# A change to a kernel

A Trainium2 kernel in Tile for eight cores. Each change is traced through the code before it is run; then its result is given, and at the end why.

## The inputs

From the reference program:

~~~python
kernel_name = 'mk_macaron_d1_jaxref_r8_658e68'
_drawn_inputs = setup_float32
def setup_float32(seed: int=0):
    np.random.seed(seed)
    _w = jnp.asarray
    def _L0_attn_setup():
        import jax, jax.numpy as jnp
        import numpy as np
        D_MODEL = 128
        N_HEADS = 16
        HEAD_DIM = D_MODEL // N_HEADS
        SCALE = HEAD_DIM ** (-0.5)
        def apply_rotary(x):
            seq_len = x.shape[-2]
            freqs = 10000.0 ** (jnp.arange(0, HEAD_DIM, 2.0, dtype=jnp.float32) / HEAD_DIM)
            t = jnp.arange(seq_len, dtype=jnp.float32)
            angles = t[:, None] * freqs[None, :]
            sin = jnp.sin(angles)[None, None]
            cos = jnp.cos(angles)[None, None]
            x1, x2 = (x[..., ::2], x[..., 1::2])
            return jnp.concatenate([x1 * cos - x2 * sin, x2 * cos + x1 * sin], axis=-1)
        key = jax.random.key(0)
        ks = jax.random.split(key, 5)
        B, T = (2, 256)
        std = D_MODEL ** (-0.5)
        return {'x': jax.random.normal(ks[0], (B, T, D_MODEL), dtype=jnp.float32), 'qkv_w': jax.random.normal(ks[1], (D_MODEL, 3 * D_MODEL), dtype=jnp.float32) * std, 'qkv_b': jnp.zeros((3 * D_MODEL,), dtype=jnp.float32), 'out_w': jax.random.normal(ks[2], (D_MODEL, D_MODEL), dtype=jnp.float32) * std, 'out_b': jnp.zeros((D_MODEL,), dtype=jnp.float32)}
    _L0_attn_in = _L0_attn_setup()
    def _L0_ffn_setup():
        import jax, jax.numpy as jnp
        import numpy as np
        B, T, C = (4, 256, 128)
        E, F, K = (8, 256, 2)
        key = jax.random.key(0)
        k0, k1, k2, k3 = jax.random.split(key, 4)
        s = lambda d: 1.0 / np.sqrt(d)
        x = jax.random.normal(k0, (B, T, C), dtype=jnp.float32)
        Wr = jax.random.normal(k1, (E, C), dtype=jnp.float32) * s(C)
        W1 = jax.random.normal(k2, (E, 2 * F, C), dtype=jnp.float32) * s(C)
        W2 = jax.random.normal(k3, (E, C, F), dtype=jnp.float32) * s(F)
        return {'x': x, 'Wr': Wr, 'W1': W1, 'W2': W2}
    _L0_ffn_in = _L0_ffn_setup()
    _d = {'L0_attn_x': _L0_attn_in['x'], 'L0_attn_qkv_w': _L0_attn_in['qkv_w'], 'L0_attn_qkv_b': _L0_attn_in['qkv_b'], 'L0_attn_out_w': _L0_attn_in['out_w'], 'L0_attn_out_b': _L0_attn_in['out_b'], 'L0_ffn_Wr': _L0_ffn_in['Wr'], 'L0_ffn_W1': _L0_ffn_in['W1'], 'L0_ffn_W2': _L0_ffn_in['W2']}
    _x0 = _d['L0_attn_x']
    _d['L0_attn_x'] = jax.random.normal(jax.random.fold_in(jax.random.key(0), 1), (4, 1024, 128), dtype=_x0.dtype)
    del _x0
    return _d
def setup_float32(seed=0):
    import zlib
    import numpy as np
    out = dict(_drawn_inputs(seed))
    spreads = {'L0_attn_qkv_b': (0.0, 0.1), 'L0_attn_out_b': (0.0, 0.1)}
    factors = {}
    for name, (base, spread) in spreads.items():
        noise = np.random.default_rng([zlib.crc32(name.encode()), seed]).standard_normal(out[name].shape)
        drawn = base * np.exp(spread * noise) if base else spread * noise
        out[name] = jnp.asarray(drawn.astype(out[name].dtype))
    for name, factor in factors.items():
        out[name] = (out[name] * factor).astype(out[name].dtype)
    return out
def setup_inputs():
    return {k: jnp.asarray(v).astype(jnp.bfloat16) for k, v in setup_float32(0).items()}
~~~

## The kernel

This version passes the check below. Parts that the changes do not touch are left out, as marked.

~~~python
from contextlib import ExitStack
import numpy as np
import ml_dtypes
import concourse.bass as bass
import concourse.tile as tile
from concourse import mybir
from concourse.mybir import EngineType
from concourse.libnrt import (
    TRN2_NUM_CORES_PER_NODE,
    PhysicalAddress,
    get_dma_mask_from_physical,
    logical_to_physical_core_id,
)
from concourse.kernels.custom_comms.operand import DstId, remote_transfer
AF = mybir.ActivationFunctionType
ALU = mybir.AluOpType
BF = mybir.dt.bfloat16
F32 = mybir.dt.float32
I32 = mybir.dt.int32
NODE = TRN2_NUM_CORES_PER_NODE
GROUP = [list(range(8))]
SCALE = 8.0 ** -0.5
SAFE = 64.0
def input_shard_spec():
    return {"L0_attn_x": (("core_a", "core_b"), "hbm", None)}
def host_consts():
    f32 = np.float32
    freqs = np.array([1.0, 10.0, 100.0, 1000.0], f32)
    t = np.arange(1024, dtype=f32)
    ang = (t[:, None] * freqs[None, :]).astype(f32).astype(np.float64)
    cos, sin = np.cos(ang), np.sin(ang)
    tab = np.zeros((2, 128, 2, 512), f32)
    for half in range(2):
        tok = half * 512 + (4 * np.arange(128)[None, :] + np.arange(4)[:, None]).reshape(-1)
        for p in range(128):
            s, i = (p % 8) // 4, p % 4
            tab[half, p, 0] = cos[tok, i]
            tab[half, p, 1] = sin[tok, i] * (-1.0 if s == 0 else 1.0)
    ident = np.eye(128).astype(ml_dtypes.bfloat16)
    mask = np.zeros((128, 16), f32)
    for p in range(128):
        mask[p, p // 8] = 1.0
    return tab, ident, mask
def phys_of(arm, rank):
    first = arm.logical - arm.logical % 8
    return logical_to_physical_core_id(first + rank, arm.node_id_4, trn_type="TRN2")
def kernel(tc, ins, outs):
    nc = tc.nc
    out = outs[0]
    x = ins["L0_attn_x"]
    qkv_w, qkv_b = ins["L0_attn_qkv_w"], ins["L0_attn_qkv_b"]
    out_w, out_b = ins["L0_attn_out_w"], ins["L0_attn_out_b"]
    wr, w1, w2 = ins["L0_ffn_Wr"], ins["L0_ffn_W1"], ins["L0_ffn_W2"]
    tab_np, ident_np, mask_np = host_consts()
    tab_d = nc.inline_tensor(tab_np, name="ropetab")
    ident_d = nc.inline_tensor(ident_np, name="ident")
    mask_d = nc.inline_tensor(mask_np, name="hmask")
    pid = nc.sync.partition_id()
    same = all(
        logical_to_physical_core_id(k, 0, trn_type="TRN2") == logical_to_physical_core_id(k, 1, trn_type="TRN2")
        for k in range(NODE)
    )
    n_arms = NODE if same else 4 * NODE
    QG = [(0, 0), (0, 1), (1, 0), (1, 1)]
    OG = [(0, 1), (1, 2), (3, 1)]
    with ExitStack() as st:
        cp = st.enter_context(tc.sbuf_pool(name="const", bufs=1))
        wp = st.enter_context(tc.sbuf_pool(name="work", bufs=2))
        cur = {}
        last_sil = []
        def psum_phase(a, b):
            if "st" in cur:
                cur["st"].close()
            cur["st"] = ExitStack()
            for tags in (a, b):
                pool = cur["st"].enter_context(tc.psum_pool(name="ps", bufs=1, reuse_waits="tile"))
                for tag, bufs in tags.items():
                    cur[tag] = (pool, bufs)
            cur["map"] = {}
            for tags in (a, b):
                for tag, bufs in tags.items():
                    if tag in "gc":
                        cur[tag][0].tile([128, 512], F32, name=tag, bufs=bufs)
        def slot(tag, shape, dt):
            tag = cur["map"].get(tag, tag)
            pool, bufs = cur[tag]
            return pool.tile(shape, dt, name=tag, bufs=bufs)
        def order(after, before):
            tc.add_manual_dep(
                after.ins, before.ins.name, mybir.DependencyInfo(mybir.DependencyClass.NoSync, mybir.DependencyReason.DATA)
            )
        def drain(gen):
            while True:
                try:
                    next(gen)
                except StopIteration as end:
                    return end.value
        yp = st.enter_context(tc.psum_pool(name="yp", bufs=1, reuse_waits="tile"))
        psum_phase({"g": 2, "c": 2}, {"v": 2})
        xb = cp.tile([128, 4, 128], BF, name="xb")
        nc.sync.dma_start(out=xb[:], in_=x[0].rearrange("(p t) c -> p t c", t=4))
        ident = cp.tile([128, 128], BF, name="ident")
        nc.scalar.dma_start(out=ident[:], in_=ident_d[:, :])
        wrn = cp.tile([8, 128], BF, name="wrn")
        nc.scalar.dma_start(out=wrn[:], in_=wr[:, :])
        w1T = [cp.tile([128, 2, 2, 2, 128], BF, name=f"w1T{k}") for k in range(4)]
        w2T = [cp.tile([128, 8, 128], BF, name=f"w2T{b}") for b in range(2)]
        w1f = w1.rearrange("e f c -> (e f) c")
        w2f = w2.rearrange("e c f -> (e c) f")
        def load_w1(k):
            nc.sync.dma_start_transpose(
                out=w1T[k][:].rearrange("p e v b f -> p (e v b f)"), in_=w1f[k * 1024 : (k + 1) * 1024, :]
            )
        def load_w2(b):
            nc.sync.dma_start_transpose(out=w2T[b][:].rearrange("p e c -> p (e c)"), in_=w2f[:, b * 128 : (b + 1) * 128])
        load_w1(0)
        load_w1(1)
        load_w1(2)
        load_w1(3)
        load_w2(0)
        load_w2(1)
        Qm = [cp.tile([128, 16, 256], BF, name=f"Qm{g}") for g in range(2)]
        for g in range(2):
            nc.gpsimd.memset(Qm[g][:].bitcast(F32), 0.0)
        wqkv = cp.tile([128, 384], BF, name="wqkv")
        nc.gpsimd.dma_start(out=wqkv[:], in_=qkv_w[:, :])
        brow = cp.tile([1, 512], BF, name="brow")
        nc.gpsimd.dma_start(out=brow[:, 0:384], in_=qkv_b[None, :])
        nc.gpsimd.dma_start(out=brow[:, 384:512], in_=out_b[None, :])
        tab = cp.tile([128, 2, 512], F32, name="tab")
        nc.sync.dma_start(out=tab[:], in_=tab_d[bass.ds(pid % 2, 1), :, :, :].rearrange("o p a n -> p (o a) n"))
        bvc = cp.tile([128, 1], BF, name="bvc")
        nc.sync.dma_start(out=bvc[:], in_=qkv_b[256:384].rearrange("(p o) -> p o", o=1))
        hmask = cp.tile([128, 16], F32, name="hmask")
        nc.gpsimd.dma_start(out=hmask[:], in_=mask_d[:, :])
        wo = cp.tile([128, 128], BF, name="wo")
        nc.gpsimd.dma_start(out=wo[:], in_=out_w[:, :])
        def w1s(e, v, b):
            return w1T[e // 2][:, e % 2, v, b, :]
        def w2s(e, b):
            return w2T[b][:, e, :]
        epst = cp.tile([128, 1], F32, name="epst")
        nc.vector.memset(epst[:], 1e-5)
        mhalf = cp.tile([128, 4], F32, name="mhalf")
        nc.vector.memset(mhalf[:], -0.5)
        onec = cp.tile([128, 1], BF, name="onec")
        nc.vector.memset(onec[:], 1.0)
        ones = cp.tile([1, 128], BF, name="ones")
        nc.vector.memset(ones[:], 1.0)
        zeros = cp.tile([128, 512], BF, name="zeros")
        nc.vector.memset(zeros[:], 0.0)
        wrT = cp.tile([128, 8], BF, name="wrT")
        x1 = [cp.tile([128, 2, 128], F32, name=f"x1_{g}") for g in range(2)]
        x2 = [cp.tile([128, 1, 128], F32, name=f"x2_{q}") for q in range(4)]
        res = [cp.tile([128, nt, 128], BF, name=f"res{o}") for o, (_, nt) in enumerate(OG)]
        gath = [cp.tile([128, 8, nt * 128], BF, name=f"gath{o}") for o, (_, nt) in enumerate(OG)]
        KT = [[cp.tile([128, 256], BF, name=f"KT{s}{g}") for g in range(2)] for s in range(2)]
        VA = [[cp.tile([128, 2, 16, 9], BF, name=f"VA{s}{g}") for g in range(2)] for s in range(2)]
        o_n = [cp.tile([128, 1, 128], BF, name=f"o_n{q}") for q in range(4)]
        for g in range(2):
            nc.gpsimd.memset(VA[0][g][:], 1.0)
        identq = cp.tile([128, 2, 128], BF, name="identq")
        def warm(k, tag, after=None, n=256):
            w = yp.tile([128, n], F32, name=tag)
            for _ in range(k):
                mm = nc.tensor.matmul(w[:], lhsT=zeros[:, 0:128], rhs=zeros[:, 0:n], start=True, stop=True)
                if after is not None:
                    order(mm, after)
            return mm
        def act_table(func, after):
            d = wp.tile([1, 1], F32, name="dummy")
            cur["table"] = nc.scalar.activation(d[:], after, func)
            return cur["table"]
        def rsqrt(var, nt, how, table=AF.Silu, after=None):
            r = wp.tile([128, nt], F32, name="rs_r")
            if how == "act":
                cur["sqrt"] = sq = nc.scalar.activation(r[:], var, AF.Sqrt, bias=epst[:], scale=1.0)
                if after is not None:
                    order(sq, after)
                act_table(table, r[0:1, 0:1])
                r2 = wp.tile([128, nt], F32, name="rs_r2")
                nc.vector.reciprocal(out=r2[:], in_=r[:])
                return r2
            cur["pow"] = nc.gpsimd.tensor_tensor(out=r[:], in0=var, in1=mhalf[:, 0:nt], op=ALU.pow)
            return r
        stats_pow = []
        for i in range(6):
            st_ = cp.tile([128, 2, 9], F32, name=f"stats_pow{i}")
            nc.gpsimd.memset(st_[:, :, 6:8], 0.0)
            nc.gpsimd.memset(st_[:, :, 8:9], 128e-5)
            stats_pow.append(st_)
        def layernorm_T(*args, **kw):
            return drain(layernorm_gen(*args, **kw))
        def layernorm_gen(src, nt, name, how, table=AF.Silu, after=None, keep=None):
            eps_stats = how == "pow"
            stats = stats_pow.pop(0) if eps_stats else wp.tile([128, nt, 6], F32, name="stats")
            width = 9 if eps_stats else 6
            mv = wp.tile([128, nt, 2], F32, name="mv")
            for t in range(nt):
                nc.vector.bn_stats(out=stats[:, t, 0:6], in_=src(t))
            for t in range(nt):
                cur["var"] = nc.vector.bn_aggr(out=mv[:, t, :], in_=stats[:, t, 0:width])
            r = rsqrt(mv[:, :, 1], nt, how, table, after)
            yield
            yield
            if nt == 1:
                yield
            if keep is not None:
                yield
            outs_ = []
            w = min(nt, 2)
            for g in range(nt // w):
                xn = wp.tile([128, w, 128], BF, name="xn")
                pt = slot("c", [128, w * 128], BF)
                for i in range(w):
                    t = w * g + i
                    cur["xn"] = nc.vector.tensor_scalar(
                        out=xn[:, i, :], in0=src(t), scalar1=mv[:, t, 0:1], scalar2=r[:, t : t + 1],
                        op0=ALU.subtract, op1=ALU.mult,
                    )
                    tr = nc.tensor.transpose(pt[:, i * 128 : (i + 1) * 128], xn[:, i, :], ident[:])
                    cur["firsttr" if i == 0 else "tr"] = tr
                    cur["tr3"] = tr
                    if "score" in cur:
                        order(tr, cur["score"])
                xnT = keep or wp.tile([128, w * 128], BF, name=f"xnT{name}", bufs=2)
                cur["xnT"] = nc.vector.tensor_copy(out=xnT[:], in_=pt[:])
                outs_.append(xnT)
            return outs_
        def router(xnTs, nt, dtype=BF):
            lg = slot("c", [128, nt, 8], F32)
            for t in range(nt):
                cur["lg"] = nc.tensor.matmul(
                    lg[:, t, :], lhsT=xnTs[t // 2][:, (t % 2) * 128 : (t % 2) * 128 + 128], rhs=wrT[:], start=True, stop=True
                )
            if "score" in cur:
                order(cur["lg"], cur["score"])
            top = wp.tile([128, nt, 8], F32, name="top")
            for t in range(nt):
                nc.vector.max(out=top[:, t, :], in_=lg[:, t, :])
            ssum = wp.tile([128, nt], F32, name="ssum")
            nc.vector.tensor_add(out=ssum[:], in0=top[:, :, 0], in1=top[:, :, 1])
            th = wp.tile([128, nt, 8], F32, name="th")
            nc.vector.scalar_tensor_tensor(
                out=th[:], in0=lg[:], scalar=2.0, in1=ssum[:, :, None].to_broadcast([128, nt, 8]),
                op0=ALU.mult, op1=ALU.subtract,
            )
            cur["tanh"] = nc.scalar.activation(th[:], th[:], AF.Tanh, scale=0.5)
            mask = wp.tile([128, nt, 8], F32, name="mask")
            if dtype == BF:
                nc.vector.tensor_tensor(out=mask[:], in0=lg[:], in1=top[:, :, 1:2].to_broadcast([128, nt, 8]), op=ALU.is_ge)
            else:
                cur["mask"] = nc.vector.tensor_scalar(
                    out=mask[:, 0], in0=lg[:, 0], scalar1=top[:, 0, 1:2], scalar2=0.25, op0=ALU.is_ge, op1=ALU.mult
                )
            rw = wp.tile([128, nt, 8], dtype, name="rw" if dtype == BF else "rwf", bufs=3)
            cur["rw"] = nc.vector.scalar_tensor_tensor(out=rw[:], in0=th[:], scalar=1.0, in1=mask[:], op0=ALU.add, op1=ALU.mult)
            if dtype == F32:
                cur["rwf"] = cur["rw"]
                rb = wp.tile([128, nt, 8], BF, name="rwb16")
                cur["rw"] = nc.vector.scalar_tensor_tensor(out=rb[:], in0=th[:], scalar=1.0, in1=mask[:], op0=ALU.add, op1=ALU.mult)
                return rw, rb
            return rw
        def start_y(nt, resid, ytag):
            n = nt * 128
            y = yp.tile([128, nt, 128], F32, name=ytag)
            if resid is not None:
                cur["ystart"] = nc.tensor.matmul(y[:], lhsT=ident[:], rhs=resid, start=True, stop=False, skip_group_check=True)
            else:
                cur["ystart"] = nc.tensor.matmul(
                    y[:].rearrange("p t c -> p (t c)"), lhsT=zeros[:, 0:128], rhs=zeros[:, 0:n], start=True, stop=False,
                    skip_group_check=True,
                )
            return y
        def scale_x(xnT, nt, rw, native, path, rtag, k, name="xs", after=None, keep=None):
            n = nt * 128
            epk = 512 // n
            xs = keep or wp.tile([128, epk, n], BF, name=f"{name}{k}")
# ... lines 279 to 291 left out
            else:
                rws = wp.tile([128, epk, n], BF, name="rws", bufs=4)
                cp_ = nc.scalar.copy(out=rws[:], in_=rwb[:])
                if after is not None and k > 0:
                    order(cp_, cur["sqrt"])
# ... lines 297 to 299 left out
        def gate_group(xnT, nt, g, name, after=None, tag="g"):
            epg, n = 2 // nt, nt * 128
            gp = slot(tag, [128, epg, 2, n], F32)
            for i in range(epg):
                for b in range(2):
                    cur["gate"] = mm = nc.tensor.matmul(
                        gp[:, i, b, :], lhsT=w1s(epg * g + i, 1, b), rhs=xnT[:], start=True, stop=True
                    )
                    if after is not None:
                        order(mm, after)
            sil = wp.tile([128, epg, 2, n], BF, name=f"{name}{g}", bufs=1)
            last_sil.append(nc.scalar.activation(sil[:], gp[:], AF.Silu))
            return sil
        def val_group(xs, nt, g, sil, path, spare=None, after=None):
            epg, n = 2 // nt, nt * 128
            epk = 4 // nt
            vp = yp.tile([128, epg, 2, n], F32, name=spare) if spare == "y" else slot(spare or "v", [128, epg, 2, n], F32)
            for i in range(epg):
                e = epg * g + i
                for b in range(2):
                    cur["val"] = nc.tensor.matmul(vp[:, i, b, :], lhsT=w1s(e, 0, b), rhs=xs[e // epk][:, e % epk, :], start=True, stop=True)
                    if after is not None:
                        order(cur["val"], after)
            act = wp.tile([128, epg, 2, n], BF, name="actg", bufs=8)
            if path == "dve":
                cur["act"] = nc.vector.tensor_mul(out=act[:], in0=vp[:], in1=sil[:])
            else:
                vs = wp.tile([128, epg, 2, n], BF, name="vs", bufs=8)
                cur["vs"] = nc.scalar.copy(out=vs[:], in_=vp[:])
                eng = nc.gpsimd if path == "pool" else nc.vector
                cur["act"] = eng.tensor_mul(out=act[:], in0=vs[:], in1=sil[:])
            return act
        def down_group(y, nt, g, act, last=False, after=None):
            epg = 2 // nt
            for i in range(epg):
                e = epg * g + i
                for b in range(2):
                    for t in range(nt):
                        cur["down"] = nc.tensor.matmul(
                            y[:, t, :], lhsT=act[:, i, b, t * 128 : (t + 1) * 128], rhs=w2s(e, b),
                            start=False, stop=(last and b == 1), skip_group_check=True,
                        )
                        if after is not None:
                            order(cur["down"], after)
        def ffn_units(xnT, nt, xs, y):
            n = nt * 128
            epk = 512 // n
            def hidden(e, bs):
# ... lines 348 to 353 left out
                act = wp.tile([128, nb, n], BF, name="act", bufs=4)
                sil = wp.tile([128, nb, n], BF, name="sil", bufs=4)
                tg = wp.tile([128, nb, n], F32, name="tg", bufs=4)
# ... lines 357 to 360 left out
            def down(e, bs, act):
                for i, b in enumerate(bs):
                    for t in range(nt):
                        nc.tensor.matmul(
                            y[:, t, :], lhsT=act[:, i, t * 128 : (t + 1) * 128], rhs=w2s(e, b),
                            start=False, stop=(e == 7 and b == 1), skip_group_check=True,
                        )
# ... lines 368 to 390 left out
        wab = cp.tile([128, 2, 2, 16, 2, 4], BF, name="wab")
        bab = cp.tile([128, 4], F32, name="bab")
        browp = cp.tile([1, 2, 2, 16, 2, 4], BF, name="browp")
        def prep_qkv():
            for j in range(2):
                src = wqkv[:, 128 * j : 128 * j + 128].rearrange("c (h i s) -> c h s i", i=4, s=2)
                nc.gpsimd.tensor_copy(out=wab[:, j, 0], in_=src)
                for s in range(2):
                    nc.gpsimd.tensor_copy(out=wab[:, j, 1, :, s, :], in_=src[:, :, 1 - s, :])
        def prep_brow(after):
            for j in range(2):
                src = brow[:, 128 * j : 128 * j + 128].rearrange("c (h i s) -> c h s i", i=4, s=2)
                order(nc.gpsimd.tensor_copy(out=browp[:, j, 0], in_=src), after)
                for s in range(2):
                    order(nc.gpsimd.tensor_copy(out=browp[:, j, 1, :, s, :], in_=src[:, :, 1 - s, :]), after)
        def prep_bias():
            pb = slot("c", [128, 4], F32)
            for j in range(4):
                mm = nc.tensor.matmul(
                    pb[:, j : j + 1], lhsT=browp[:, j // 2, j % 2].rearrange("c h s i -> c (h s i)"), rhs=ones[0:1, 0:1],
                    start=True, stop=True,
                )
                order(mm, pe["last"])
            return nc.vector.tensor_copy(out=bab[:], in_=pb[:])
        bb = cp.tile([128, 128], F32, name="bb")
        def prep_out_bias():
            pb = slot("c", [128, 128], F32)
            for k, (lhsT, rhs) in enumerate([(bvc[:].to_broadcast([128, 128]), wo[:]), (ones[:], brow[:, 384:512])]):
                mm = nc.tensor.matmul(pb[:], lhsT=lhsT, rhs=rhs, start=(k == 0), stop=(k == 1))
                order(mm, pe["last"])
            cur["bb"] = nc.scalar.copy(out=bb[:], in_=pb[:])
        def residual(grp, y):
            cur["x1"] = nc.vector.tensor_tensor(
                out=x1[grp][:], in0=y[:], in1=bb[:, None, :].to_broadcast([128, 2, 128]), op=ALU.add
            )
        qrs = [cp.tile([128, 256], BF, name=f"qr{g}") for g in range(2)]
        def mask_q(grp, heads):
            for h in heads:
                cur["masked"] = nc.vector.tensor_scalar(
                    out=Qm[grp][:, h, :], in0=qrs[grp][:], scalar1=hmask[:, h : h + 1], scalar2=None, op0=ALU.mult
                )
        def spread_q(grp, heads):
            for h in heads:
                nc.sync.dma_start(out=Qm[grp][8 * h : 8 * h + 8, h, :], in_=qrs[grp][8 * h : 8 * h + 8, :])
        def qkv(grp, y):
# ... lines 436 to 444 left out
            def values():
                vps = slot("c", [128, 2, 128], F32)
                for t in range(2):
                    cur["vmm"] = nc.tensor.matmul(
                        vps[:, t, :], lhsT=layer[:, t * 128 : (t + 1) * 128], rhs=wqkv[:, 256:384], start=True, stop=True
                    )
                copy = nc.scalar.copy if grp == 0 else nc.vector.tensor_copy
                cur["va"] = copy(out=VA[0][grp][:, :, :, 0:8], in_=vps[:].rearrange("p t (h d) -> p t h d", d=8))
            for j in (1, 0):
                pp = slot("c", [128, 2, 256], F32)
# ... lines 455 to 459 left out
                for k in range(2):
                    tt = wp.tile([128, 256], F32, name=f"ab{k}")
# ... lines 462 to 507 left out
        def collect(grps):
            return tc.collective(
                replica_groups=GROUP, shared_outs=[gath[o][:] for o in grps], sems=len(grps), alternate_barrier_sems=True
            )
        def gather(cc, grp, sem):
            gt = gath[grp]
            for arm in tc.SwitchCoreId([mybir.EngineType.Pool], n=n_arms):
                r = arm.logical % 8
                dst = phys_of(arm, 0)
                pa = PhysicalAddress.from_phys(dst)
                mask = get_dma_mask_from_physical(arm.pa.phys, dst)
                bits = [b for b in range(16) if mask >> b & 1]
                use = sum(1 << b for b in bits[:8])
                cc.remote_dma_fused([
                    remote_transfer(
                        dst_ids=[DstId(rid=pa.rid, pnc=pa.pnc)], dma_engine_mask=use, remote_sem=sem.sem,
                        src=res[grp][:].rearrange("p t c -> p (t c)"), dst=gt[:, r, :],
                    )
                ])
                if r == 0:
                    cc.wait_inc(sem, 64, acquire=[gt[:]])
        accs = {}
        def start_acc(q, nt):
            acc = yp.tile([128, nt, 16, 9], F32, name="a")
            mm = nc.tensor.matmul(
                acc[:].rearrange("p q h d -> p (q h d)"), lhsT=zeros[:, 0:128], rhs=zeros[:, 0 : nt * 144],
                start=True, stop=False, skip_group_check=True,
            )
            order(mm, cur["score"])
            for t in range(nt):
                accs[q + t] = (acc, t)
        def attn_chunks(q, nt, blocks):
            return [(q, nt, kts, h, 8 // len(kts) // nt, last) for (kts, last) in blocks for h in range(0, 16, 8 // len(kts) // nt)]
        def scores(ch):
            q, nt, kts, h, nh, last = ch
            grp, t0 = QG[q]
            n = nt * 128
            sp = slot("s", [128, len(kts), nh, n], F32)
            for k, (s, kg, kt) in enumerate(kts):
                cur["score"] = nc.tensor.matmul(
                    sp[:, k, :, :], lhsT=KT[s][kg][:, kt * 128 : kt * 128 + 128],
                    rhs=Qm[grp][:, h : h + nh, t0 * 128 : t0 * 128 + n], start=True, stop=True,
                )
            return sp
        def expo(sp):
            p = wp.tile([128, 1024], BF, name="p", bufs=4)
            cur["exp"] = nc.scalar.activation(p[:], sp[:].rearrange("p k i n -> p (k i n)"), AF.Exp, scale=SCALE)
            return p
        def pv(ch, p):
            q, nt, kts, h0, nh, last = ch
            for i in range(nh):
                h = h0 + i
                for k, (s, kg, kt) in enumerate(kts):
                    for qt in range(nt):
                        c = ((nh * k + i) * nt + qt) * 128
                        cur["pv"] = nc.tensor.matmul(
                            accs[q + qt][0][:, accs[q + qt][1], h, :], lhsT=p[:, c : c + 128],
                            rhs=VA[s][kg][:, kt, h, :], start=False, stop=(last and k == len(kts) - 1), skip_group_check=True,
                        )
        normed = set()
        def normalise(q):
            normed.add(q)
            acc, t = accs[q]
            a = acc[:, t]
            rc = wp.tile([128, 16], F32, name="rc")
            nc.vector.reciprocal(out=rc[:], in_=a[:, :, 8])
            last = nc.vector.tensor_mul(
                out=o_n[q][:].rearrange("p q (h d) -> p (q h) d", d=8), in0=a[:, :, 0:8],
                in1=rc[:, :, None].to_broadcast([128, 16, 8]),
            )
            return last
# ... lines 579 to 592 left out
        def out_proj(q):
            drain(out_proj_gen(q))
        def out_proj_gen(q):
# ... lines 596 to 601 left out
            oT = wp.tile([128, nt * 128], BF, name="oT")
# ... lines 603 to 613 left out
        xnT_keep = {q: cp.tile([128, 128], BF, name=f"xnT_keep{q}") for q in (1, 2)}
        xs_keep = {q: [cp.tile([128, 4, 128], BF, name=f"xs_keep{q}{k}") for k in range(2)] for q in (1, 2)}
        vs_keep = {q: [cp.tile([128, 2, 2, 128], BF, name=f"vs_keep{q}{g}") for g in range(4)] for q in (1, 2)}
        x2_keep = cp.tile([128, 2, 128], F32, name="x2_keep")
        ident32 = cp.tile([128, 128], F32, name="ident32")
# ... lines 619 to 649 left out
        def back(q, ytag, ys):
            box = []
            yield from front_half(q, False, box)
            while q > len(done):
                yield
            yield from ffn_bg(box[0], 1, box[1], ytag, ys)
        def add_res(o, q, y, t=0):
            return nc.vector.tensor_add(out=res[o][:, t : t + 1, :], in0=y, in1=x2[q][:])
        flag = cp.tile([1, 1], I32, name="flag")
        def check_scores():
            bd = cp.tile([128, 16, 8], BF, name="bd")
            first = nc.vector.tensor_copy(out=bd[:], in_=hmask[:, :, None].to_broadcast([128, 16, 8]))
            order(first, cur["qr"])
            am = cp.tile([128, 6], F32, name="am")
# ... lines 664 to 669 left out
            mx = cp.tile([128, 2], F32, name="mx")
            nc.vector.tensor_reduce(out=mx[:, 0:1], in_=am[:, 0:4], axis=mybir.AxisListType.X, op=ALU.max)
            nc.vector.tensor_reduce(out=mx[:, 1:2], in_=am[:, 4:6], axis=mybir.AxisListType.X, op=ALU.max)
            sq = cp.tile([128, 2], BF, name="sq")
# ... lines 674 to 677 left out
            nr = cp.tile([128, 2], F32, name="nr")
            nc.vector.tensor_copy(out=nr[:], in_=nrm[:])
            ok = cp.tile([128, 1], BF, name="ok")
# ... lines 681 to 688 left out
        o_max = [cp.tile([128, 32, 8], BF, name=f"o_max{g}") for g in range(2)]
        def attention_with_max():
            keys = [(s_, kg) for s_ in range(2) for kg in range(2)]
            for g in range(2):
                qv = Qm[g][:].rearrange("p h (t n) -> p (h t) n", t=2)
                with tc.For_i(0, 32) as i:
# ... lines 695 to 697 left out
                    m2 = wp.tile([128, 2], F32, name="half_max")
# ... lines 699 to 702 left out
                    m = wp.tile([128, 1], F32, name="row_max")
                    nc.vector.tensor_reduce(out=m[:], in_=m2[:], axis=mybir.AxisListType.X, op=ALU.max)
                    nm = wp.tile([128, 1], F32, name="neg_max")
                    nc.vector.tensor_scalar(out=nm[:], in0=m[:], scalar1=-SCALE, scalar2=None, op0=ALU.mult)
                    p = wp.tile([128, 2, 512], BF, name="p_max")
# ... lines 708 to 713 left out
                    pT = wp.tile([128, 1024], BF, name="pT")
                    nc.vector.tensor_copy(out=pT[:], in_=pt[:])
                    acc = yp.tile([128, 9], F32, name="y")
# ... lines 717 to 723 left out
                    rc = wp.tile([128, 1], F32, name="rc_max")
# ... lines 725 to 730 left out
        def guard(ss):
            nc.gpsimd.tensor_copy(out=ident32[:], in_=ident[:])
            safe = nc.values_load(flag[0:1, 0:1], engines=engines, min_val=0, max_val=128)
            with tc.If(safe < 128, preferred_fallthrough_block=False):
                attention_with_max()
                for g in range(2):
                    for t in range(2):
                        oc = wp.tile([128, 128], BF, name="oc")
# ... lines 739 to 744 left out
                        oT = wp.tile([128, 128], BF, name="oT_max")
# ... lines 746 to 763 left out
                out=identq[:, i, :], in0=ident[:], scalar1=0.25 / (1 + i), scalar2=None, op0=ALU.mult
            )
            order(scaled_ident, cur["xnT"])
        pt = slot("c", [128, 8], BF)
        nc.tensor.transpose(pt[:], wrn[:], ident[0:8, 0:8])
        nc.vector.tensor_copy(out=wrT[:], in_=pt[:])
        plain1 = [[xn1[g][:, None, :].to_broadcast([128, 2, 256])] * 4 for g in range(2)]
        pe = {"last": None}
        acts, sils = [{}, {}], [{}, {}]
        def gates(grp, g):
            sils[grp][g] = gate_group(xn1[grp], 2, g, "silAB"[0:3] + "AB"[grp], pe["last"])
            pe["last"] = cur["gate"]
        def vals(grp, g, path, spare=None):
            acts[grp][g] = val_group(plain1[grp], 2, g, sils[grp][g], path, spare, pe["last"])
            pe["last"] = cur["val"]
        def pair_downs(hs, e0, tag, after):
            ye = slot(tag, [128, 2, 2, 128], F32)
            for i in range(2):
                for t in range(2):
                    for b in range(2):
                        cur["down"] = nc.tensor.matmul(
                            ye[:, i, t, :], lhsT=hs[i](b, t), rhs=w2s(e0 + i, b), start=(b == 0), stop=(b == 1),
                            skip_group_check=True,
                        )
                        order(cur["down"], after)
            return ye
        def native(act):
            return [lambda b, t, i=i: act[i][:, 0, b, t * 128 : (t + 1) * 128] for i in range(2)]
        def rw_pair(grp, e0, n):
            return rw1[:, 2 * grp : 2 * grp + 2, e0 : e0 + n].rearrange("p t e -> p e t")[:, :, :, None].to_broadcast([128, n, 2, 128])
        def scale_dve(ye, grp, k, i0=0, n=2):
            ys = wp.tile([128, n, 2, 128], BF, name=f"ys{grp}{k}{i0}", bufs=1)
            cur["ys"] = nc.vector.tensor_tensor(out=ys[:], in0=ye[:, i0 : i0 + n], in1=rw_pair(grp, 2 * k + i0, n), op=ALU.mult)
            cur["ysap"] = ys[:]
            return [ys[:, i] for i in range(n)]
        def scale_act(ye, grp, k, i0=0, n=2):
            res_ = []
            for i in range(i0, i0 + n):
                ys = wp.tile([128, 2, 128], BF, name=f"ysa{grp}{k}{i}", bufs=1)
                for t in range(2):
                    e = 2 * k + i
                    nc.scalar.activation(ys[:, t, :], ye[:, i, t, :], AF.Copy, scale=rwf1[:, 2 * grp + t, e : e + 1])
                res_.append(ys[:])
            return res_
        def combine1(y, yss, tanh, last, after):
            for j, ys in enumerate(yss):
                cur["comb"] = nc.tensor.matmul(
                    y[:], lhsT=identq[:, 1 if tanh else 0, :], rhs=ys, start=False, stop=(last and j == len(yss) - 1),
                    skip_group_check=True,
                )
                order(cur["comb"], after)
        gates(0, 0)
        gates(0, 1)
        rw1 = router(xn1, 4)
        rwf1 = cp.tile([128, 4, 8], F32, name="rwf1")
        nc.vector.tensor_copy(out=rwf1[:], in_=rw1[:])
        ye, ysl = {}, []
        def downsA(k):
            ye[k] = pair_downs(native([acts[0][2 * k], acts[0][2 * k + 1]]), 2 * k, "ccvv"[k], pe["last"])
            pe["last"] = cur["down"]
        def valsA(g):
            vals(0, g, "pool" if g in (1, 3) else "dve", "y" if g in (2, 5) else None)
            if g == 3:
                prep_brow(cur["act"])
                return cur["vs"]
        for g in range(2, 8):
            for v in {2: [0], 3: [1, 2]}.get(g, [g - 1]):
                vs3 = valsA(v) or None
            gates(0, g)
            if g == 4:
                order(vs3, last_sil[-1])
        valsA(7)
        yA = start_y(2, xb[:, 0:2, :], "a")
        order(cur["ystart"], pe["last"])
        for k in range(4):
            downsA(k)
        ysl = [scale_act(ye[0], 0, 0), scale_dve(ye[1], 0, 1), scale_act(ye[2], 0, 2), scale_dve(ye[3], 0, 3)]
        def combineA(k):
            combine1(yA, ysl[k], False, k == 3, pe["last"])
            pe["last"] = cur["comb"]
        combineA(0)
        combineA(1)
        gates(1, 0)
        combineA(2)
        combineA(3)
        gates(1, 1)
        last_comb = pe["last"]
        for g in range(2):
            nc.gpsimd.tensor_copy(out=KT[1][g][0:1, 0:1], in_=acts[0][3][0:1, 0, 0, 0:1])
        last_comb = pe["last"]
        vals(1, 0, "dve")
        actB = [cur["act"]]
        for g in (2, 3):
            gates(1, g)
        prep_out_bias()
        vals(1, 1, "pool")
        bias = prep_bias()
        actB.append(cur["act"])
        for g in (4, 5):
            gates(1, g)
        drain(qkv(0, yA))
        exchange(0)
        order(cur["firsttr"], pe["last"])
        order(actB[0], cur["var"])
        order(cur["xn"], actB[0])
        order(bias, cur["xnT"])
        tr2, v2, masked, pow2 = cur["tr"], cur["vmm"], cur["masked"], cur["pow"]
        pe["last"] = tr2
        for g in (2, 3):
            vals(1, g, "pool")
            actB.append(cur["act"])
        pe["last"] = cur["qk"]
        for g in (6, 7):
            gates(1, g)
            order(last_sil[-1], cur["vs"])
        order(act_table(AF.Exp, epst[0:1, 0:1]), last_sil[-1])
        order(cur["va"], cur["table"])
        for m in actB[1:]:
            order(m, pow2)
        ysB = []
        for k in range(2):
            ye = pair_downs(native([acts[1][2 * k], acts[1][2 * k + 1]]), 2 * k, "v", v2)
            scale_dve(ye, 1, k)
            ysB.append(cur["ysap"])
            order(cur["ys"], masked)
        pair_sum = wp.tile([128, 2, 2, 128], BF, name="pair_sum", bufs=1)
        nc.gpsimd.tensor_tensor(out=pair_sum[:], in0=ysB[0], in1=ysB[1], op=ALU.add)
        def front1():
            yB = yp.tile([128, 2, 128], F32, name="y")
            for g in range(4, 8):
                pe["last"] = cur["score"]
                vals(1, g, "dve", "m")
                yield
            ye = pair_downs(native([acts[1][4], acts[1][5]]), 4, "m", cur["score"])
            scale_dve(ye, 1, 2)
            both = wp.tile([128, 2, 2, 128], BF, name="both", bufs=1)
            nc.vector.tensor_tensor(out=both[:], in0=pair_sum[:], in1=cur["ysap"], op=ALU.add)
            yield
            ye = pair_downs(native([acts[1][6], acts[1][7]]), 6, "m", cur["score"])
            ys = scale_dve(ye, 1, 3)
            yield
            order(
                nc.tensor.matmul(yB[:], lhsT=ident[:], rhs=xb[:, 2:4, :], start=True, stop=False, skip_group_check=True),
                cur["score"],
            )
            combine1(yB, [both[:, i] for i in range(2)], False, False, cur["score"])
            yield
            combine1(yB, ys, False, True, cur["score"])
            yield
            yield from qkv(1, yB)
            exchange(1)
            yield
        def kts(*blocks):
            return [(s, kg, kt) for s, kg in blocks for kt in range(2)]
        psum_phase({"s": 2}, {"m": 2})
        cur["map"] = {"c": "m", "v": "m"}
        every = [(kts((0, 0), (0, 1)), False), (kts((1, 0), (1, 1)), True)]
        chunks = attn_chunks(0, 2, [(kts((0, 0)), False), (kts((1, 0)), False)])
        nF = len(chunks)
        chunks += attn_chunks(0, 1, [(kts((0, 1)), False), (kts((1, 1)), True)])
        chunks += attn_chunks(1, 1, [(kts((0, 1), (1, 1)), True)])
        for q in (2, 3):
            chunks += attn_chunks(q, 1, every)
        bg, chk = front1(), check_scores()
        def later(q):
            box = []
            yield from back(q, "y", box)
            add_res(0, q, box[0][:])
            with collect([0]) as cc:
                gather(cc, 0, cc.sems[0])
            done.append(q)
        kept = []
        def last_kept():
            yield from front_half(2, True, [])
            kept.append(2)
        b0, b1, b2 = later(0), front_half(1, True, []), last_kept()
        def gens(i):
            if i < nF - 2:
                return [bg]
            if i < nF + 8:
                return [chk, chk]
            active = [b0, b1, b2] if i % 2 or i > nF + 40 or i < nF + 22 else [b0, b2]
            return active if i < nF + 44 or i == nF + 47 or not kept else active + [keep_warm()]
        def keep_warm():
            w = slot("m", [128, 256], F32)
            for _ in range(2):
                nc.tensor.matmul(w[:], lhsT=zeros[:, 0:128], rhs=zeros[:, 0:256], start=True, stop=True)
            yield
        def check(ss):
            drain(chk)
            guard(ss)
        p = run_attention(
            chunks, gens, {nF - 2: lambda: drain(bg)},
            {nF + 5: check, **{i: (lambda ss, q=q: normalise(q)) for q, i in enumerate((nF + 7, nF + 15, nF + 31))}},
        )
        for b in (b0, b1, b2):
            drain(b)
        order(act_table(AF.Silu, epst[0:1, 0:1]), cur["exp"])
        normalise(3)
        psum_phase({"g": 2, "c": 2}, {"v": 2})
        last_pv = cur["pv"]
        order_T = [(2, 0), (2, 1), (1, 0), (1, 1), (2, 2), (2, 3), (1, 2), (1, 3)]
        cur["gate"] = last_pv
        silT = [gate_group(xnT_keep[q], 1, g, f"silT{q}", cur["gate"]) for q, g in order_T[:2]]
        yT = yp.tile([128, 2, 128], F32, name="y")
        def start_yT(i, after):
            mm = nc.tensor.matmul(
                yT[:, i, :], lhsT=ident32[:], rhs=x2_keep[:, i, :], start=(i == 0), stop=False, skip_group_check=True
            )
            order(mm, after)
            return mm
        proj3 = out_proj_gen(3)
        ystart = start_yT(0, cur["gate"])
        next(proj3)
        order(cur["otr"], ystart)
        ystart = start_yT(1, cur["otr"])
        drain(proj3)
        order(cur["proj"], ystart)
        cur["gate"] = cur["proj"]
        for n in range(2, 8):
            q, g = order_T[n]
            silT.append(gate_group(xnT_keep[q], 1, g, f"silT{q}", cur["gate"], "ggvvggvv"[n]))
            if n == 6:
                gate6 = cur["gate"]
        last_gate = cur["gate"]
        (xnT,) = layernorm_T(lambda t: x2[3][:, t, :], 1, "3", "pow")
        var3, pow3 = cur["var"], cur["pow"]
        actT = []
        for n, (q, g) in enumerate(order_T):
            act = wp.tile([128, 1, 2, 2, 128], BF, name=f"actT{n}")[:, 0]
            eng = nc.gpsimd if n in (0, 3) else nc.vector
            m = eng.tensor_mul(out=act[:], in0=vs_keep[q][g][:], in1=silT[n][:])
            if n in (1, 2):
                order(m, var3)
                order(cur["xn"], m)
            elif n == 3:
                order(m, pow3)
            elif n == 0:
                order(pow3, m)
            elif n == 4:
                order(m, cur["xn"])
                order(cur["xnT"], m)
            else:
                order(m, cur["xnT"])
            actT.append(act)
        lastT = m
        def down_t(n, after, last=False):
            q, g = order_T[n]
            down_group(yT[:, q - 1 : q, :], 1, g, actT[n], last, after)
        down_t(0, gate6)
        order(cur["tr3"], cur["down"])
        order(cur["tr3"], last_gate)
        for n in (1, 2):
            down_t(n, cur["tr3"])
        down_t(4, cur["down"])
        sil = [gate_group(xnT, 1, 0, "silC", cur["down"])]
        rw, rw16 = router([xnT], 1, F32)
        order(cur["lg"], cur["gate"])
        down_t(3, cur["lg"])
        sil.append(gate_group(xnT, 1, 1, "silC", cur["down"]))
        y = yp.tile([128, 128], F32, name="a")
        yE = {}
        plain = [xnT[:, None, :].to_broadcast([128, 4, 128])] * 2
        def combine(g):
            for e in (2 * g, 2 * g + 1):
                mm = nc.tensor.matmul(
                    y[:], lhsT=ident[:], rhs=ysb[g][:, e % 2, :], start=(e == 0), stop=(e == 5), skip_group_check=True
                )
                order(mm, cur["down"])
            cur["comb"] = mm
        ysb = [wp.tile([128, 2, 128], BF, name=f"ysb{g}") for g in range(4)]
        acts, mul = {}, {}
        def val_c(g, xs=plain, after=None):
            acts[g] = val_group(xs, 1, g, sil[g], "pool" if g == 1 else "dve", None, after)
            mul[g] = cur["act"]
        last_mask, rw_ops = cur["mask"], (cur["rwf"], cur["rw"])
        val_c(0, plain, cur["gate"])
        val_c(1, plain, cur["val"])
        down_t(5, cur["val"])
        sil.append(gate_group(xnT, 1, 2, "silC", cur["down"]))
        order(last_sil[-1], cur["vs"])
        down_t(6, cur["gate"])
        order(lastT, last_mask)
        for m in rw_ops:
            order(m, lastT)
            order(mul[0], m)
        rwb = slot("c", [128, 2, 128], F32)
        xs3 = wp.tile([128, 4, 128], BF, name="xs3")
        for i in range(2):
            rwmm = nc.tensor.matmul(
                rwb[:, i, :], lhsT=rw16[:, 0, 6 + i : 7 + i].to_broadcast([128, 128]), rhs=ident[:], start=True, stop=True
            )
            order(rwmm, cur["down"])
        sil.append(gate_group(xnT, 1, 3, "silC", rwmm))
        scaled = nc.vector.tensor_tensor(
            out=xs3[:, 2:4, :], in0=rwb[:], in1=xnT[:, None, :].to_broadcast([128, 2, 128]), op=ALU.mult
        )
        val_c(2, plain, cur["gate"])
        cur["down"] = cur["val"]
        def down_c(g):
            yE[g] = slot("ccg"[g], [128, 2, 128], F32)
            for i in range(2):
                for b in range(2):
                    mm = nc.tensor.matmul(
                        yE[g][:, i, :], lhsT=acts[g][:, i, b, :], rhs=w2s(2 * g + i, b), start=(b == 0), stop=(b == 1),
                        skip_group_check=True,
                    )
                    order(mm, cur["down"])
            cur["down"] = mm
            if g == 2:
                ys = nc.vector.tensor_tensor(
                    out=ysb[g][:], in0=yE[g][:], in1=rw[:, 0, 4:6][:, :, None].to_broadcast([128, 2, 128]), op=ALU.mult
                )
                order(ys, mul[3])
                return
            for i in range(2):
                cur["ysb"] = nc.scalar.activation(ysb[g][:, i, :], yE[g][:, i, :], AF.Copy, scale=rw[:, 0, 2 * g + i : 2 * g + i + 1])
        down_c(0)
        val_c(3, [None, xs3], cur["down"])
        down_t(7, cur["val"], True)
        res1 = nc.scalar.copy(out=res[1][:], in_=yT[:])
        order(res1, cur["ysb"])
        cc = st.enter_context(collect([1, 2]))
        gather(cc, 1, cc.sems[0])
        down_c(1)
        down_c(2)
        combine(0)
        for i in range(2):
            for b in range(2):
                cur["down"] = nc.tensor.matmul(
                    y[:], lhsT=acts[3][:, i, b, :], rhs=w2s(6 + i, b), start=False, stop=False, skip_group_check=True
                )
        combine(1)
        combine(2)
        add_res(2, 3, y[:, None, :])
        gather(cc, 2, cc.sems[1])
        cur["st"].close()
        ov = out.rearrange("b (h p t) c -> p (b h) (t c)", h=2, t=4)
        with tc.If(pid == 0):
            for o, (q, nt) in enumerate(OG):
                store = nc.sync.dma_start(out=ov[:, :, q * 128 : (q + nt) * 128], in_=gath[o][:])
                if o == 1:
                    tc.add_manual_dep(
                        store.ins, cur["comb"].ins.name, mybir.DependencyInfo(mybir.DependencyClass.Sync, mybir.DependencyReason.DATA)
                    )
~~~

## The check

Each version is built for the chip and then run in the instruction-level simulator with its race detector on. The run must end, and the outputs must be finite and agree with the reference within bounds. A version can fail by a data race, a semaphore race, a deadlock, NaN or inf, wrong values, a read of memory that it has not written, or a refusal by the build. The simulator fills memory that was never written with NaN and refuses most reads of bytes that still belong to an earlier tile. Tile gives a tile its slot at its first write; tiles of one tag take their slots in the order in which the code first writes them, while other ready work may be reordered; a deadlock over slots is found when the kernel is built.

## Change 1, to the kernel above

~~~diff
--- before.py
+++ after.py
@@ -62,7 +62,7 @@
     )
     n_arms = NODE if same else 4 * NODE
     QG = [(0, 0), (0, 1), (1, 0), (1, 1)]
-    OG = [(0, 1), (1, 2), (3, 1)]
+    OG = [(0, 1), (1, 1), (2, 2)]
     with ExitStack() as st:
         cp = st.enter_context(tc.sbuf_pool(name="const", bufs=1))
         wp = st.enter_context(tc.sbuf_pool(name="work", bufs=2))
@@ -962,7 +962,7 @@
         normalise(3)
         psum_phase({"g": 2, "c": 2}, {"v": 2})
         last_pv = cur["pv"]
-        order_T = [(2, 0), (2, 1), (1, 0), (1, 1), (2, 2), (2, 3), (1, 2), (1, 3)]
+        order_T = [(1, 0), (1, 1), (2, 0), (2, 1), (1, 2), (1, 3), (2, 2), (2, 3)]
         cur["gate"] = last_pv
         silT = [gate_group(xnT_keep[q], 1, g, f"silT{q}", cur["gate"]) for q, g in order_T[:2]]
         yT = yp.tile([128, 2, 128], F32, name="y")
@@ -1081,7 +1081,9 @@
         down_c(0)
         val_c(3, [None, xs3], cur["down"])
         down_t(7, cur["val"], True)
-        res1 = nc.scalar.copy(out=res[1][:], in_=yT[:])
+        res1 = nc.scalar.copy(out=res[1][:, 0, :], in_=yT[:, 0, :])
+        order(res1, last_sil[-1])
+        res1 = nc.scalar.copy(out=res[2][:, 0, :], in_=yT[:, 1, :])
         order(res1, cur["ysb"])
         cc = st.enter_context(collect([1, 2]))
         gather(cc, 1, cc.sems[0])
~~~

### Trace

1. The hunks.
 - `OG` goes from `(1, 2), (3, 1)` to `(1, 1), (2, 2)`: `res[1]`/`gath[1]` shrink to one tile, and `res[2]`/`gath[2]` grow to two.
 - `order_T` puts q=1 before q=2 in each block of four. It touches the `silT`/`actT` tiles, `xnT_keep`, `vs_keep` and the halves of `yT`.
 - The single copy of `yT` to `res[1]` becomes two ScalarE copies, to `res[1][:, 0]` and `res[2][:, 0]`, with `order(res1, last_sil[-1])` added.

2. Shapes under the new `OG`. `res` is [128,1,128], [128,1,128], [128,2,128]; `gath` is [128,8,128], [128,8,128], [128,8,256]. The stores use `ov[:, :, q * 128 : (q + nt) * 128]`: columns 0:128, 128:256, 256:512, covering all 512 once. Each tile matches its slice. The SBUF total is unchanged, since one 128-column tile moves from index 1 to index 2.

3. Semaphores. Does a smaller or larger payload change the counts? `use` takes eight mask bits and the wait is `cc.wait_inc(sem, 64, ...)`: eight senders times eight engines gives 64, whatever the bytes. `collect([1, 2])` still has two semaphores, one per `gather`. Nothing moves here.

4. `order_T` trips. n=0 is (1,0), tag "g"; n=2 is (2,0), tag "v"; n=7 is (2,3), tag "v". Tags depend on n alone, so slot order is as before. Names `silT10`, `silT20` and so on stay distinct. `xnT_keep` and `vs_keep` for q=1 and 2 belong to `front_half`, left out, but `b1` and `b2` are both drained before this point.

5. Accumulation in `yT`. `start_yT(0)` has `start=True` and `start_yT(1)` has `start=False`; both precede `proj` on TensorE through the `order` calls, and `down_t(0, gate6)` is later still. The Trainium skill states that a first matmul clears bits across the whole bank, and that later matmuls without it overwrite where the bit is clear and add where it is set. With one clear, before both halves, neither half loses a sum. Downs run n = 0,1,2,4,3,5,6,7: half 0 receives n = 0,1,4,5 and half 1 receives 2,3,6,7. Four groups each, as needed.

6. Is the stop flag on the wrong half? `down_t(7, ..., True)` now stops half 1, where it used to stop half 0. The skill says that `last_mm` has no observable effect, and these matmuls carry `skip_group_check=True`. The question closes there.

7. Could the first ScalarE copy read half 0 while `down_t(7)` writes half 1 in the same bank? The copy follows `down_t(7)` in the code, and Tile serialises same-bank accesses by two engines within a tensor, so the copy waits. The added edge to `last_sil[-1]` points to an earlier ScalarE instruction that does not depend on the copy, so it forms no cycle. A [128,128] F32 PSUM read with a BF16 SBUF write is legal for ScalarE.

8. Who writes each byte of the new `res[2]`, whose planes are 0 for q=2 and 1 for q=3? The second copy writes `res[2][:, 0, :]` from `yT[:, 1, :]`. The last query tile is finished by `add_res(2, 3, y[:, None, :])`, which the diff leaves alone. The helper is `add_res(o, q, y, t=0)` with `out=res[o][:, t : t + 1, :]`. With t defaulted to 0 it writes plane 0 again: q=3's result replaces q=2's. Write-after-write dependencies order the two, so no race.

9. Plane 1 of `res[2]`: no printed line writes it. `res` appears only in its allocation, `add_res`, the two copies and `gather`; its pool is `const`, open from the start, and each of its tiles has a name of its own, `res{o}`, so no earlier tile shares the slot. It therefore holds the simulator's NaN fill. `gather(cc, 2, ...)` sends `res[grp][:].rearrange("p t c -> p (t c)")`, 256 columns, of which 128:256 are NaN. They land in `gath[2][:, r, 128:256]`, and the store places them in output columns 384:512. Left-out parts (`exchange`, `guard`) are not relied on.

10. Weighing. Every schedule sends the unwritten plane, so the failure is certain on the printed lines. The misplaced q=3 values in columns 256:384 would be wrong too, but NaN is met first, at the transfer or in the output. The forecast is a failure by NaN; the same fault could be reported as a read of never-written memory.

Verdict before the run: it produces NaN or inf (chance of passing: 3 in 100).

### Result

The version read memory that it had not written, or went out of bounds.

~~~text
concourse.bass_interp.WorkerFailure: Worker process crashed during simulation: 1 (exit code 1), 3 (exit code 1), 4 (exit code 1), 5 (exit code 1), 6 (exit code 1)
Worker 1 raised RuntimeError: Attempt to read data for sbuf tensor res2_167 (id: 37) accessed memory that's partially uninitialized
(The other workers' errors are in this exception's `raised`, and on stderr.)
~~~

## Trying a fix

Steps 8 and 9 found this fault: the message's sbuf tensor res2_167, read by worker 1, is `res[2]`, partially uninitialized because `add_res(2, 3, y[:, None, :])` defaults to plane 0. A repair must direct query tile 3 to plane 1, leaving plane 0 to the second copy.

~~~diff
--- before.py
+++ after.py
@@ -1098,5 +1098,5 @@
         combine(1)
         combine(2)
-        add_res(2, 3, y[:, None, :])
+        add_res(2, 3, y[:, None, :], 1)
         gather(cc, 2, cc.sems[1])
         cur["st"].close()
~~~

With t=1 the add writes `res[2][:, 1:2, :]`, shape [128, 1, 128] like `x2[3]`, and the ScalarE copy alone fills plane 0. The send of 256 columns then reads written bytes only, and columns 256:512 get tiles 2 and 3 in order. Counts and SBUF space are unchanged. The remaining risk is a second fault in the reordered `order_T` tail, such as a cycle with left-out edges or a mismatch of halves; both look unlikely. Chance of passing: 90 in 100.

The patched version passed the check.

The run confirms that the argument `1` cures the fault, and that the order edges, counts and flags of the rest pass together; no hunk was tested alone, and the patched version was not run on a chip. The patch keeps all of the change, adds no order and gives up no overlap. The other printed call, `add_res(0, q, box[0][:])`, writes the one-tile `res[0]`, so its default plane is right.

## Why change 1 failed

The check fails a version that reads memory it has not written, and the message shows such a read of `res[2]` stopped with an error. That the reader is `gather(cc, 2, cc.sems[1])` is likely, as it is the only printed read of `res[2]`. Before the change `res[2]` had one tile, so `t=0` filled it, and one copy filled both tiles of `res[1]`. By the code a chip would be harmed too (not run): output columns 256:384 would hold q=3's values and 384:512 stale bytes.

The trace in hindsight. Steps 8 and 9 decided it, by the default `t=0` and the unwritten plane; the form in which the fault shows was forecast wrongly.

Step 9's "They land in `gath[2][:, r, 128:256]`, and the store places them in output columns 384:512" is false for this run: the read was refused, so that send did not complete and no NaN of it reached the store. Step 10's "NaN is met first" is false likewise; the refused read, which step 10 named last, came first.

Recounted and sound: half 0 of `yT` gets n = 0, 1, 4, 5 and half 1 gets 2, 3, 6, 7. The overwritten q=2 result, the other effect of the default `t=0`, is cured by the same argument `1`. The failing run ended before it could settle step 3. The patched version passed with the counts, the stop flag on half 1 alone and the two copies of `yT` unchanged, which agrees with steps 3, 6 and 7.

To carry over. When a change regroups tiles into differently sized send buffers, list for each plane of each buffer the line that writes it, default index arguments included, and expect the simulator to refuse the send that reads an unwritten plane.
